# A change to a kernel

A Trainium2 kernel in raw Bass. Each change is traced through the code before it is run; then its result is given, and at the end why.

## The inputs

From the reference program:

~~~python
kernel_name = 'mk_gnn_resnorm_d1_gnn_r64_a62aba'
_drawn_inputs = setup_inputs
def setup_inputs(seed: int=0):
    np.random.seed(seed)
    _w = jnp.asarray
    def _rec_inputs():
        import jax
        import jax.numpy as jnp
        _gk = jax.random.key(seed)
        x = -0.0003713 + 1 * jax.random.normal(jax.random.fold_in(_gk, 1), (100000, 128), jnp.float32)
        src = jax.random.randint(jax.random.fold_in(_gk, 2), (50000,), 0, 100000, jnp.int32)
        dst = jnp.minimum((100000 * jax.random.uniform(jax.random.fold_in(_gk, 3), (50000,)) ** 2.0).astype(jnp.int32), 99999)
        _o = jnp.argsort(dst, stable=True)
        src = src[_o]
        dst = dst[_o]
        edge_attr_64 = 0.000155561 + 1.00019 * jax.random.normal(jax.random.fold_in(_gk, 11), (50000, 64), jnp.float32)
        return (x, src, dst, edge_attr_64)
    x, src, dst, edge_attr_64 = _rec_inputs()
    def _L0_gnn_setup():
        import jax, jax.numpy as jnp
        import numpy as np
        N, E, D, ED = (100000, 9375, 128, 64)
        RMS_EPS = 1.1920929e-07
        DEG_POWER = 0.5
        key = jax.random.key(seed)
        ks = jax.random.split(key, 12)
        s = 0.05
        return {'x': jax.random.normal(ks[0], (N, D), jnp.float32), 'edge_index': jax.random.randint(ks[1], (2, E), 0, N, jnp.int32), 'edge_attr': jax.random.normal(ks[2], (E, ED), jnp.float32), 'W1n': jax.random.normal(ks[3], (D, D), jnp.float32) * s, 'b1n': jnp.zeros((D,), jnp.float32), 'W2n': jax.random.normal(ks[4], (D, D), jnp.float32) * s, 'b2n': jnp.zeros((D,), jnp.float32), 'W1e': jax.random.normal(ks[5], (ED, D), jnp.float32) * s, 'b1e': jnp.zeros((D,), jnp.float32), 'W2e': jax.random.normal(ks[6], (D, D), jnp.float32) * s, 'b2e': jnp.zeros((D,), jnp.float32), 'gin_eps': jnp.float32(0.0), 'rms_w': jnp.ones((D,), jnp.float32)}
    _L0_gnn_all = _L0_gnn_setup()
    _L0_gnn_in = {k: v for k, v in _L0_gnn_all.items() if k in ('W1n', 'b1n', 'W2n', 'b2n', 'W1e', 'b1e', 'W2e', 'b2e', 'gin_eps', 'rms_w')}
    del _L0_gnn_all
    return {'x': x, 'src': src, 'dst': dst, 'edge_attr_64': edge_attr_64, 'L0_gnn_W1n': _L0_gnn_in['W1n'], 'L0_gnn_b1n': _L0_gnn_in['b1n'], 'L0_gnn_W2n': _L0_gnn_in['W2n'], 'L0_gnn_b2n': _L0_gnn_in['b2n'], 'L0_gnn_W1e': _L0_gnn_in['W1e'], 'L0_gnn_b1e': _L0_gnn_in['b1e'], 'L0_gnn_W2e': _L0_gnn_in['W2e'], 'L0_gnn_b2e': _L0_gnn_in['b2e'], 'L0_gnn_gin_eps': _L0_gnn_in['gin_eps'], 'L0_gnn_rms_w': _L0_gnn_in['rms_w']}
def setup_inputs(seed=0):
    import zlib
    import numpy as np
    out = dict(_drawn_inputs(seed))
    spreads = {'L0_gnn_b1n': (0.0, 0.413),
     'L0_gnn_b2n': (0.0, 0.1),
     'L0_gnn_b1e': (0.0, 2.0),
     'L0_gnn_b2e': (0.0, 2.0),
     'L0_gnn_rms_w': (1.0, 0.2)}
    factors = {'edge_attr_64': 6.833, 'L0_gnn_W1e': 6.826, 'L0_gnn_W2e': 5.415}
    for name, (base, spread) in spreads.items():
        noise = np.random.default_rng([zlib.crc32(name.encode()), seed]).standard_normal(out[name].shape)
        drawn = base * np.exp(spread * noise) if base else spread * noise
        out[name] = jnp.asarray(drawn.astype(out[name].dtype))
    for name, factor in factors.items():
        out[name] = (out[name] * factor).astype(out[name].dtype)
    return out
~~~

## The kernel

This version passes the check below. Parts that the changes do not touch are left out, as marked.

~~~python
import concourse.bass as bass
from concourse import mybir
from contextlib import ExitStack
class Count:
    def __init__(self, i, per, base, first=1, last=2):
        self.i, self.per, self.base, self.first, self.last = i, per, base, first, last
    def __add__(self, k):
        return Count(self.i, self.per, self.base + k, self.first, self.last)
    def __sub__(self, k):
        return Count(self.i, self.per, self.base - k, self.first, self.last)
    def __mul__(self, k):
        return Count(self.i, self.per * k, self.base * k, self.first, self.last)
# ... lines 13 to 21 left out
def build(nc, x, src, dst, edge_attr, W1n, b1n, W2n, b2n, W1e, b1e, W2e, b2e, gin_eps, rms_w, out):
    f32 = mybir.dt.float32
    bf16 = mybir.dt.bfloat16
    f16 = mybir.dt.float16
    i32 = mybir.dt.int32
    ALU = mybir.AluOpType
    ACT = mybir.ActivationFunctionType
    P = 128
    N, D = x.shape
    E, ED = edge_attr.shape
    RMS_EPS = 1.1920929e-07
    EPS_FLOOR = 1e-12
    LN_EPS = 1e-05
    TB = 4
    W = TB * P
    EQUAL = 7
    T = -(-E // (P * EQUAL * 2 * TB)) * EQUAL * 2 * TB
    TG = T // EQUAL
    TF = TG // 2
    SEG = P * TG
    G = EQUAL + 1
    TILES = [TF, TF] + [TG] * (G - 2)
    FIRST = [sum(TILES[:s]) for s in range(G)]
    ENDS = [sum(TILES[:s + 1]) for s in range(G)]
    START = [P * (T - ENDS[s]) for s in range(G)]
    BATCHES = T // TB
    END_BATCH = [n // TB for n in ENDS]
    PAIRS = BATCHES // 2
    REST = E - START[0]
    FULL_P, LAST_T = REST // TF, REST % TF
    assert 0 < FULL_P < P and 0 < LAST_T and TF % TB == 0 and BATCHES % 2 == 0
    NO_NODE = 2 * N
    XS = 34
# ... lines 55 to 60 stand in the diff
    assert TF % CHUNK == 0 and T % CHUNK == 0
    DR = 4
    JOIN_STEP = 5
    JOIN_AT = 2
    ROWS = FULL_P // 32 * 32
    SKIP = 1000000.0
    BIG = 65536.0
    LOW = 2 * P
    HIGH = -(-N // LOW)
    HIGH += HIGH % 2
    CS = 4
    KEYS_AT, KEYS_TURN_AT, LISTS_AT, TURN_AT, JOINS_AT, OPS = 1, 3, 8, 40, 46, 2
    CHUNK_BITS = 2
    KCH = 1 << CHUNK_BITS
    KEYS = KCH * P
    HIGHS = -(-N // KEYS)
    DIGIT = 2048
    CANDS = -(-E // DIGIT)
    COLS = HIGHS + CANDS
    assert COLS <= W // 2 and 2 * HIGH <= HIGHS * KCH and HIGH <= W and DIGIT * CANDS < 65504
    assert E < 65504 and (N + P) * 2 < 2 ** 24
    NPP = N // P
    NREM = N - NPP * P
    BN = 16
    SPB = BN // TB
    BROWS = BN * P
    BLOCKS = -(-N // BROWS)
    LASTC = (N - (BLOCKS - 1) * BROWS) // P
    assert 0 < LASTC < BN and NREM
    STEPS = SPB * BLOCKS
    XR, AR = 4, 4
    RR, ZR = 4, 16
    OUT_LAG = 6
    OR = 4
# ... lines 95 to 99 left out
    agg_d = nc.dram_tensor("agg_scratch", (N + P, D), f32)
    agg_rows = agg_d[:, :]
    key_d = nc.dram_tensor("src_key_scratch", (T * P,), f16)
    spill_d = nc.dram_tensor("sums_scratch", (P, T, D), f32)
    with ExitStack() as ctx:
        def sb(name, shape, dt=f32):
            return ctx.enter_context(nc.sbuf_tensor(name, shape, dt))
        def sem(name):
            return ctx.enter_context(nc.semaphore(name))
        def sems(name, n):
            return [sem(f"{name}{i}") for i in range(n)]
        ident = sb("ident", [P, P])
# ... lines 112 to 117 left out
        w1e = sb("w1e", [2 * ED, D])
        w2e = sb("w2e", [D, D])
        w1n = sb("w1n", [D, D])
        w2n = sb("w2n", [D, D])
        b1e_c = sb("b1e_c", [D, 1])
        b1n_c = sb("b1n_c", [D, 1])
        rms_b = sb("rms_b", [P, D])
# ... lines 125 to 130 left out
        bias_r = sb("bias_r", [3, 2, D])
        bias_p = sb("bias_p", [3, 3, 2, D], bf16)
        bias = sb("bias", [P, 2, TB, D], bf16)
# ... lines 134 to 136 left out
        joined = sb("joined", [P, G, D])
        thr_i = sb("thr_i", [1, BLOCKS], i32)
        counting = ctx.enter_context(ExitStack())
        def sb(name, shape, dt=f32):
            return counting.enter_context(nc.sbuf_tensor(name, shape, dt))
# ... lines 142 to 147 left out
        def sb(name, shape, dt=f32):
            return listing.enter_context(nc.sbuf_tensor(name, shape, dt))
# ... lines 150 to 152 left out
        def sb(name, shape, dt=f32):
            return ctx.enter_context(nc.sbuf_tensor(name, shape, dt))
        staged = sb("staged", [P, STAGES, CHUNK, D])
        persistent, early = ctx, ctx.enter_context(ExitStack())
        def sb(name, shape, dt=f32):
            return early.enter_context(nc.sbuf_tensor(name, shape, dt))
        xs = sb("xs", [P, XS, TB, D])
        zeros = sb("zeros", [P, BN, D])
# ... lines 161 to 163 left out
        dst_low = sb("dst_low", [P, BATCHES])
# ... lines 165 to 168 left out
        high_b = sb("high_b", [BATCHES, W], f16)
# ... lines 170 to 195 left out
        def sb(name, shape, dt=f32):
            return stepping.enter_context(nc.sbuf_tensor(name, shape, dt))
        steps = sb("steps", [P, CS, TB, LOW], f16)
        stepping.close()
        def sb(name, shape, dt=f32):
            return early.enter_context(nc.sbuf_tensor(name, shape, dt))
        picks = sb("picks", [P, 2, KCH, W], f16)
        summing = early.enter_context(ExitStack())
        def sb(name, shape, dt=f32):
            return summing.enter_context(nc.sbuf_tensor(name, shape, dt))
        oh_hi = sb("oh_hi", [P, CS, TB, HIGH], f16)
        cnt = sb("cnt", [P, 2, HIGH])
        cnt_i = sb("cnt_i", [P, 2, HIGH], i32)
        digit_i = sb("digit_i", [P, 2, HIGH], i32)
        change = sb("change", [P, P])
        corner = sb("corner", [P, 2, P])
        ones_f = sb("ones_f", [P, P])
        rows_b = sb("rows_b", [P, 3, G, P])
        masked = sb("masked", [P, G, P])
        cand_i = sb("cand_i", [P, CANDS], i32)
        cand_part_i = sb("cand_part_i", [P, 2, CANDS], i32)
        cand_key = sb("cand_key", [P, CANDS])
        cand_new = sb("cand_new", [P, CANDS])
        cand_own = sb("cand_own", [P, CANDS])
        cand_len = sb("cand_len", [P, CANDS])
        cand_len_i = sb("cand_len_i", [P, CANDS], i32)
        cand_low_i = sb("cand_low_i", [P, CANDS], i32)
        summing.close()
        def sb(name, shape, dt=f32):
            return early.enter_context(nc.sbuf_tensor(name, shape, dt))
        sums = sb("sums", [P, SUMP, 2 * TB, D])
        picked = sb("picked", [P, 2, TB, COLS], f16)
        weights = sb("weights", [P, 2, TB, D])
        he = sb("he", [P, 2, W])
        msg = sb("msg", [P, 2, TB, D])
        early.close()
# ... lines 232 to 245 stand in the diff
        mean2 = sb("mean2", [P, 2, BN])
        apart2 = sb("apart2", [P, 2, BN])
        within = sb("within", [P, 2, BN])
        between = sb("between", [P, 2, BN])
        total = sb("total", [P, 2, BN])
        variance = sb("variance", [P, 2, BN])
        spread = sb("spread", [P, 2, BN])
        neg_mean = sb("neg_mean", [P, 4, BN])
        offset = sb("offset", [P, 4, BN])
        rstd = sb("rstd", [P, 4, BN])
        ps = [ctx.enter_context(nc.psum_tensor(f"bank{i}", [P, 512], f32)) for i in range(8)]
        src_padded = sem("src_padded")
        dst_padded = sem("dst_padded")
        src_first = sem("src_first")
        src_rest = sem("src_rest")
        dst_in = sem("dst_in")
        tops_in = sem("tops_in")
        thr_ready = sem("thr_ready")
        ea_padded = sem("ea_padded")
        wts_in = sem("wts_in")
        bias_in = sem("bias_in")
        consts = sem("consts")
        ident_s = sem("ident_s")
        zero_set = sem("zero_set")
        agg_zeroed = sems("agg_zeroed", 2)
        dchain = sem("dchain")
        bias_ready = sem("bias_ready")
        iota_set = sem("iota_set")
        dst_set = sem("dst_set")
# ... lines 275 to 294 left out
        xs_in = sems("xs_in", XS)
# ... lines 296 to 302 left out
        deg_picked = sem("deg_picked")
# ... lines 304 to 312 left out
        msg_ready = sem("msg_ready")
        weighed = sem("weighed")
        summed = sem("summed")
        spilled = sems("spilled", 2)
# ... lines 317 to 319 left out
        joined_ready = sem("joined_ready")
        group_done = sem("group_done")
        xn_in = sems("xn_in", XR)
        ag_in = sems("ag_in", AR)
        ag_first = sems("ag_first", SPB)
        out_sent = sems("out_sent", OR)
        cT_done = sem("cT_done")
        cT_ready = sem("cT_ready")
# ... lines 328 to 353 left out
        def at(n):
            return n.value() if isinstance(n, Count) else n
        def need(eng, s, value):
            if isinstance(value, Count):
                assert value.per * value.first + value.base > 0
            if not (isinstance(value, int) and value <= 0):
                eng.wait_ge(s, at(value))
# ... lines 361 to 371 left out
        def run_nodes(eng, step, tail, alone_too=True):
            unroll = SPB * XR
# ... lines 374 to 389 left out
        def live(n, total):
            return not isinstance(n, int) or 0 <= n < total
        def below(m, limit):
            return m < limit if isinstance(m, int) else m.below(limit)
# ... lines 394 to 397 left out
        def late(B):
            return isinstance(B, int) and B >= BLOCKS - 2
        def scaled_steps(n, u, lag, near):
            if not isinstance(n, int) or n < STEPS + 4:
# ... lines 402 to 405 left out
        def block_loads(B, ring):
            return (B // ring + 1 + (isinstance(B, int) and B == BLOCKS - 1)) * 16
        def ag_landed(B, slot):
            return block_loads(B, AR) - 16 * (slot == 0)
        def place(n, u):
            return n // SPB, (u // SPB) % XR, (u // SPB) % AR, (u % SPB) * TB
        ZERO_FIRST, ZERO_THEN = 8, 20
        ZERO_AHEAD = len(agg_zeroed)
        ZERO_TILES = -(-NPP // BN)
# ... lines 415 to 417 left out
        def count_bank(b, j):
            return ps[COUNTS[(2 * b + j // 2) % 3]][:, j % 2 * (W // 2):j % 2 * (W // 2) + COLS]
# ... lines 420 to 425 left out
        def groups_by(b):
            return sum(e <= b for e in END_BATCH)
# ... lines 428 to 431 left out
        def h_bank(f):
            return ps[7 if f else 3][:, 0:W // 2]
# ... lines 434 to 441 left out
        def block_rows(t, B):
            lo, w = (N - BROWS * (B + 1), BN) if B < BLOCKS - 1 else (NREM, LASTC)
            return t[lo:lo + w * P, :].rearrange("(p i) d -> p i d", p=P)
        def store_step(eng, B, o, k):
# ... lines 446 to 448 left out
            eng.dma_start(block_rows(out, B)[:, c:c + w, :], on[:, o, c:c + w, :]).then_inc(out_sent[o], 16)
        @block.sync
        def _(sp):
# ... lines 452 to 463 left out
            def zero(first, last):
                for k in range(first, min(last, ZERO_TILES)):
                    c, w = k * BN, min(BN, NPP - k * BN)
# ... lines 467 to 500 left out
                    if s > 0:
                        rows(0, P, s, t, end - t)
                    else:
                        rows(0, 112, s, t, end - t)
                        rows(112, FULL_P, s, t, end - t)
                        if last_rows(s, t, end):
                            rows(FULL_P, FULL_P + 1, s, t, last_rows(s, t, end))
            def spill(q):
                sp.wait_ge(summed, (q + 1) * 2 * TB)
                need(sp, spilled[q % 2], 16 * (q // 2))
                sp.dma_start(spill_d[:, q * 2 * TB:(q + 1) * 2 * TB, :], sums[:, q % SUMP, :, :]).then_inc(spilled[q % 2], 16)
            sp.wait_ge(high_out, 16)
            sp.wait_ge(ea_padded, 1)
            for q in range(ER):
                row_loads(q)
                edge_loads(q)
            zero(ZERO_THEN, ZERO_TILES)
            sp.dma_start(agg_d[NPP * P:N, :], zeros[0:NREM, 0, :]).then_inc(agg_zeroed[ZERO_TILES % ZERO_AHEAD], 16)
            sp.dma_start(agg_d[N:N + P, :], zeros[:, 0, :]).then_inc(agg_zeroed[(ZERO_TILES + 1) % ZERO_AHEAD], 16)
            for q in range(ER, PAIRS):
                edge_loads(q)
                row_loads(q)
                if q >= SPILL_LAG:
                    spill(q - SPILL_LAG)
            def load_block(tile, slot, whole, B, landed):
                if B == BLOCKS - 1:
                    sp.dma_start(tile[:, slot, 0:LASTC, :], block_rows(whole, B)).then_inc(landed, 16)
                    sp.dma_start(tile[0:NREM, slot, LASTC, :], whole[0:NREM, :]).then_inc(landed, 16)
                else:
                    sp.dma_start(tile[:, slot, :, :], block_rows(whole, B)).then_inc(landed, 16)
# ... lines 531 to 543 stand in the diff
            for q in range(2):
                sp.wait_ge(spilled[q], 16 * len(range(q, PAIRS, 2)))
# ... lines 546 to 551 stand in the diff
                    sp.wait_ge(z_ready, (B - XR + 1) * SPB)
                    load_block(xn, B % XR, x, B, xn_in[B % XR])
                C, o = B - OUT_LAG, (B - OUT_LAG) % OR
                if C == BLOCKS - 1:
                    for k in range(SPB // 2):
                        store_step(sp, C, o, k)
                    sp.wait_ge(fin_dve, 2 * SPB)
                    sp.dma_start(out[0:NREM, :], on[0:NREM, o, LASTC, :]).then_inc(out_sent[o], 16)
                elif C >= 0:
                    sp.wait_ge(fin_ready, (C + 1) * SPB)
                    sp.wait_ge(fin_last, (C + 1) * SPB)
                    if late(C):
                        sp.wait_ge(fin_dve, SPB)
                    sp.dma_start(block_rows(out, C), on[:, o, :, :]).then_inc(out_sent[o], 16)
            for o in range(OR):
                blocks = len(range(o, BLOCKS, OR))
                sp.wait_ge(out_sent[o], 16 * (blocks + SPB * int((BLOCKS - 1) % OR == o)))
        @block.gpsimd
        def _(pool):
            pool.memset(src_x[ROWS:P, 0:TF], 0).then_inc(src_padded, 1)
            pool.wait_ge(src_padded, 1)
            pool.memset(ident[:, :], 0.0).then_inc(consts, 1)
            pool.memset(low_m[:, :], 1.0).then_inc(consts, 1)
            pool.memset(up_m[:, :], 1.0).then_inc(consts, 1)
            pool.iota(iota_i[:, :], pattern=[[1, HIGH]], base=0, channel_multiplier=0).then_inc(consts, 1)
            pool.wait_ge(consts, 3)
            pool.affine_select(out=ident[:, :], in_=ident[:, :], compare_op=ALU.not_equal, fill=1.0, base=0,
                               pattern=[[-1, P]], channel_multiplier=1).then_inc(ident_s, 1)
            pool.iota(key_i[:, :], pattern=[[P, KCH]], base=0, channel_multiplier=1).then_inc(consts, 1)
            for view, groups in zip(runs(gidx_i), GROUPS_OF):
# ... lines 582 to 591 left out
            def gather(t):
                b, j = t // TB, t % TB
                if j == 0 and b >= XS:
                    pool.wait_ge(msg_ready, b - XS + 1)
                if t == TF:
                    pool.wait_ge(src_rest, 16 * (G - 1))
                pool.indirect_dma_start(out=xs[:, b % XS, j, :], out_offset=None, in_=x,
                                        in_offset=bass.IndirectOffsetOnAxis(ap=src_x[:, t:t + 1], axis=0)
                                        ).then_inc(xs_in[b % XS], 16)
            def chunk_scatters(k):
                return 16 * sum(CHUNK - ((c + 1) * CHUNK in ENDS) for c in range(k % STAGES, k + 1, STAGES))
            def reload(k):
                if k >= CHUNKS:
                    return
                for q in range(max(0, ((k + 1) * CHUNK - 1) // (2 * TB) - 1), ((k + 1) * CHUNK - 1) // (2 * TB) + 1):
                    pool.wait_ge(spilled[q % 2], 16 * (q // 2 + 1))
                if k >= STAGES:
                    pool.wait_ge(scattered[k % STAGES], chunk_scatters(k - STAGES))
                pool.dma_start(staged[:, k % STAGES, :, :], spill_d[:, k * CHUNK:(k + 1) * CHUNK, :]
# ... lines 611 to 623 left out
            def join(s):
                last = ENDS[s] // CHUNK - 1
                pool.wait_ge(joined_ready, s + 1)
# ... lines 627 to 639 left out
            for t in range(XS * TB):
# ... lines 641 to 643 left out
            for t in range(XS * TB, T):
# ... lines 645 to 654 left out
            def node_step(n, u):
                m, s = n - 6, (u - 6) % 4
                if live(m, STEPS) and not mixed_alone(m):
                    _, xsl, _, h = place(m, u - 6)
                    pool.wait_ge(rms_ready, at(m + 1))
                    need(pool, z_ready, m - 1)
                    apart(pool, pool_passed)
                    for j in range(TB):
                        last = pool.tensor_scalar(xsc[:, s % 2, j, :], xn[:, xsl, h + j, :], rms[:, s, j:j + 1], 1.0,
                                                  ALU.mult, ALU.mult)
                    last.then_inc(xsc_ready, 1)
                for m, w in scaled_steps(n, u, 18, 15):
                    if ended_alone(m):
                        continue
                    if isinstance(m, int) and m == END_ALONE:
                        pool.wait_ge(fin_ready, END_ALONE)
                    v, B, o, h = w % ZR, m // SPB, (w // SPB) % OR, (w % SPB) * TB
                    tiles = range(TB - 1 if not isinstance(B, int) or B < SPLIT else 2)
                    if isinstance(B, int) and B == BLOCKS - 1:
                        tiles = ()
                    if h == 0:
                        pool.wait_ge(mean_ready, at(B + 1))
                        pool.wait_ge(rstd_ready, at(B + 1))
                        need(pool, out_sent[o], B // OR * 16)
                        apart(pool, pool_passed)
                    for j in tiles:
                        last = pool.tensor_scalar(on[:, o, h + j, :], z[:, v, j, :],
# ... lines 682 to 688 left out
        def _(act):
# ... lines 690 to 711 left out
            for b in range(BATCHES):
# ... lines 713 to 719 left out
                if b == KEYS_AT + 3:
                    act.wait_ge(high_turned, 1)
                    act.activation(high_b[:, :], ps[2][0:BATCHES, :], ACT.Copy).then_inc(high_ready, 1)
            def take_inputs(b, u):
                act.wait_ge(eaT_done, at(b + 1))
                need(act, h_done, b - 1)
                act.activation(eaT[:, u % 2, :], ps[2][:, 0:W // 2], ACT.Copy).then_inc(eaT_ready, 1)
# ... lines 727 to 736 left out
            def edge_step(b):
                m, r = b - 3, (b - 3) % 2
                if b < BATCHES:
                    act.wait_ge(h_done, b + 1)
                    need(act, m_done, b - 1)
                    if b == 0:
                        act.wait_ge(digits_ready, 1)
                    for f in range(2):
                        last = act.activation(he[:, b % 2, :].rearrange("p (a f e) -> p f a e", f=2, e=P)[:, f, :, :],
                                              h_bank(f).rearrange("p (a e) -> p a e", e=P), ACT.Relu, bias=b1e_c[:, 0:1])
                    last.then_inc(h_ready, 1)
                if 0 <= m < BATCHES and r == 0:
                    q = m // 2
                    act.wait_ge(deg_ready, q + 1)
                    need(act, ds_ready, q)
                    act.activation(root[:, :], deg[:, m % DR:m % DR + 2, :].rearrange("p b j -> p (b j)"), ACT.Sqrt
                                   ).then_inc(root_ready, 1)
                    act.wait_ge(root_ready, q + 1)
                    need(act, weighed, m - 2)
                    act.activation(ds[:, q % 2, :], root[:, :], ACT.Copy, scale=eps_inv[:, 0:1]).then_inc(ds_ready, 1)
                if 0 <= m < BATCHES:
                    act.wait_ge(msg_ready, m + 1)
                    act.wait_ge(ds_ready, m // 2 + 1)
                    need(act, summed, (m - 1) * TB)
                    for j in range(TB):
                        last = act.activation(weights[:, r, j, :], msg[:, r, j, :], ACT.Copy,
                                              scale=ds[:, m // 2 % 2, r * TB + j:r * TB + j + 1])
                    last.then_inc(weighed, 1)
                if b + 1 < BATCHES:
                    square_last(b + 1)
                    take_inputs(b + 1, b + 1)
# ... lines 768 to 773 stand in the diff
            act.wait_ge(wts_in, 16 * WEIGHTS)
            square_last(0)
            take_inputs(0, 0)
            pick_last(0)
            for b in range(BATCHES + JOIN_STEP + 1):
                edge_step(b)
            def root_variance(k, c):
                act.wait_ge(variance_ready, at(k + 1))
                need(act, rstd_ready, k - 1)
                act.activation(spread[:, c % 2, :], variance[:, c % 2, :], ACT.Sqrt, bias=ln_eps[:, 0:1],
                               scale=1.0 / D).then_inc(spread_ready, 1)
            def node_step(n, u):
                m, v, s = n - 6, (u - 6) % ZR, (u - 6) % 4
                if live(m, STEPS):
                    act.wait_ge(ssq_ready, at(m + 1))
                    need(act, z_ready, m - 3)
                    act.activation(rms[:, s, :], ssq[:, v // SPB, s * TB:s * TB + TB], ACT.Sqrt, bias=rms_eps[:, 0:1],
                                   scale=1.0 / D).then_inc(rms_ready, 1)
                m, s = n - 2, (u - 2) % 2
                if live(m, STEPS):
                    act.wait_ge(cT_done, at(m + 1))
                    need(act, hn_done, m - 1)
                    act.activation(cT[:, s, :], ps[s][:, :], ACT.Copy).then_inc(cT_ready, 1)
                m, s = n - 3, (u - 3) % 2
                if live(m, STEPS):
                    act.wait_ge(hn_done, at(m + 1))
                    need(act, o_done, m - 1)
                    act.activation(hn[:, s, :], ps[2 + s][:, :], ACT.Relu, bias=b1n_c[:, 0:1]).then_inc(hn_ready, 1)
                k, c = (n - 16) // SPB, ((u - 16) // SPB) % 4
                if u % SPB == 0 and live(k, BLOCKS) and not late(k):
# ... lines 804 to 807 left out
                m, v, s = n - 5, (u - 5) % ZR, (u - 5) % 4
                if live(m, STEPS):
                    act.wait_ge(res_ready, at(m + 1))
                    if s == 0:
                        need(act, variance_ready, m // SPB - 3)
                    for j in range(TB):
                        last = act.activation(squares[:, j, :], res[:, s, j, :], ACT.Square,
                                              accum_out=ssq[:, v // SPB, s * TB + j:s * TB + j + 1])
                    last.then_inc(ssq_ready, 1)
                for m, w in scaled_steps(n, u, 20, 16):
                    v, B, o, h = w % ZR, m // SPB, (w // SPB) % OR, (w % SPB) * TB
                    share = 3 if ended_alone(m) else 1 if not isinstance(B, int) or B < SPLIT else 2 if B < BLOCKS - 2 else 1 if B < BLOCKS - 1 else 2 if m < STEPS - 1 else 0
                    act.wait_ge(offset_ready, at(B + 1))
                    if h == 0:
                        need(act, out_sent[o], B // OR * 16)
                    for j in range(TB - share, TB):
                        last = act.activation(on[:, o, h + j, :], z[:, v, j, :], ACT.Identity,
# ... lines 825 to 829 left out
            for k in range(SPB // 2, SPB):
                store_step(act, BLOCKS - 1, (BLOCKS - 1) % OR, k)
        @block.vector
        def _(dve):
# ... lines 834 to 858 left out
            def make_lists():
# ... lines 860 to 938 left out
                link(dve.tensor_scalar(bias_p[:, 0, :, :], bias_p[:, 0, :, :], ident[0:3, 0:1], None, ALU.mult))
                yield
                for k in range(1, 3):
                    link(dve.scalar_tensor_tensor(bias_p[:, 0, :, :], bias_p[:, k, :, :], ident[0:3, k:k + 1],
                                                  bias_p[:, 0, :, :], ALU.mult, ALU.add))
                    yield
                dve.tensor_copy(bias[0:3, :, :, :], bias_p[:, 0, :, :].unsqueeze(2).to_broadcast([3, 2, TB, D])
                                ).then_inc(bias_ready, 1)
                yield
            def turned(k):
                for first, n in ((0, TB), (TB, G - TB)):
                    yield (slice(first, first + n),
                           ps[ROW_BANKS[k][first // TB]][:, 0:n * P].rearrange("p (g q) -> p g q", q=P))
# ... lines 952 to 1066 left out
            for b in range(BATCHES):
# ... lines 1068 to 1079 left out
            dve.tensor_tensor(change[:, 1:P], ident[:, 1:P], ident[:, 0:P - 1], ALU.subtract)
            dve.tensor_copy(change[:, 0:1], ident[:, 0:1])
            link(dve.memset(corner[:, :, :], 0.0))
            dve.tensor_copy(corner[:, 0, 0:1], ident[:, P - 1:P])
            dve.tensor_scalar(corner[:, 1, 0:1], ident[:, P - 1:P], -1.0, None, ALU.mult)
            dve.wait_ge(counted, BATCHES)
            dve.tensor_copy(cnt[:, 0, :], ps[0][:, 0:HIGH])
            dve.tensor_copy(cnt[:, 1, :], ps[1][:, 0:HIGH]).then_inc(cnt_ready, 1)
# ... lines 1088 to 1096 left out
            dve.tensor_scalar(cand_len_i[:, :], ps[6][:, 0:CANDS], 0.25, None, ALU.add)
            link(dve.tensor_tensor(cand_new[:, :], cand_new[:, :], ps[6][:, 0:CANDS], ALU.mult))
# ... lines 1099 to 1102 left out
            dve.tensor_scalar(cnt_i[:, 0, :], ps[4][:, 0:HIGH], 0.5, 0.25, ALU.mult, ALU.add)
            link(dve.tensor_scalar(cnt_i[:, 1, :], ps[5][:, 0:HIGH], 0.5, 0.25, ALU.mult, ALU.add))
# ... lines 1105 to 1112 left out
            dve.memset(sums[:, SUMP - 1, 2 * TB - 1, :], 0.0)
# ... lines 1114 to 1124 left out
            def floor_degrees(b):
                dve.wait_ge(deg_picked, b + 1)
# ... lines 1127 to 1131 left out
            def sum_tile(b, j):
                t, q, k = b * TB + j, b // 2 % SUMP, b % 2 * TB + j
                if j == 0:
                    dve.wait_ge(weighed, b + 1)
                if k == 0 and b // 2 >= SUMP:
                    dve.wait_ge(spilled[b // 2 % 2], 16 * ((b // 2 - SUMP) // 2 + 1))
                    freed = groups_by(b // 2 * 2 - 2 * SUMP + 2)
                    if freed > groups_by(b // 2 * 2 - 2 * SUMP):
                        dve.wait_ge(tails_summed, freed)
                need(dve, summed, t)
                dve.scalar_tensor_tensor(sums[:, q, k, :], sums[:, (q - (k == 0)) % SUMP, (k - 1) % (2 * TB), :],
                                         cont[:, t:t + 1], weights[:, b % 2, j, :],
                                         ALU.mult, ALU.add).then_inc(summed, 1)
            def messages(b):
                s = b % 2
                dve.wait_ge(xs_in[b % XS], (b // XS + 1) * 16 * TB)
                dve.wait_ge(m_done, b + 1)
                need(dve, weighed, b - 1)
                dve.tensor_tensor(msg[:, s, :, :].rearrange("p j d -> p (j d)"), ps[4 + s][:, :],
                                  xs[:, b % XS, :, :].rearrange("p j d -> p (j d)"), ALU.add).then_inc(msg_ready, 1)
            for b in range(BATCHES + 4):
                picking, found, mixed, adding = b + 1 < BATCHES, 0 <= b - 1 < BATCHES, 0 <= b - 2 < BATCHES, b >= 4
# ... lines 1154 to 1156 left out
                for c in range(3 + TB):
# ... lines 1158 to 1161 left out
                    if found:
                        if c == 0:
                            degree(b - 1, 2)
                        if c == 1:
                            degree(b - 1, 3).then_inc(deg_picked, 1)
# ... lines 1167 to 1170 left out
                    if b < BATCHES:
# ... lines 1172 to 1179 left out
            dve.tensor_copy(ps[6][:, :].rearrange("p (j d) -> p j d", d=D),
                            rms_b[:, :].unsqueeze(1).to_broadcast([P, TB, D])).then_inc(w_set, 1)
            dve.wait_ge(w_set, 1)
            def invert_spread(k, c):
                dve.wait_ge(spread_ready, at(k + 1))
                need(dve, fin_last, (k - 3) * SPB)
                dve.reciprocal(rstd[:, c, :], spread[:, c % 2, :]).then_inc(rstd_ready, 1)
            def set_offset(k, c):
                dve.wait_ge(rstd_ready, at(k + 1))
                dve.tensor_tensor(offset[:, c, :], neg_mean[:, c, :], rstd[:, c, :], ALU.mult
                                  ).then_inc(offset_ready, 1)
            def part_means(k, c):
                dve.wait_ge(parts_ready, at(k + 1))
# ... lines 1193 to 1197 left out
            def sum_parts(k, c):
                dve.wait_ge(between_ready, at(k + 1))
                dve.tensor_tensor(total[:, c % 2, :], between[:, c % 2, :], within[:, c % 2, :], ALU.add
                                  ).then_inc(total_ready, 1)
            def set_variance(k, c):
                dve.wait_ge(total_ready, at(k + 1))
# ... lines 1204 to 1210 left out
            def node_step(n, u):
                m, s = n - 4, (u - 4) % RR
                if live(m, STEPS):
                    _, xsl, _, h = place(m, u - 4)
                    dve.wait_ge(o_done, at(m + 1))
                    need(dve, ssq_ready, m - RR + 1)
                    need(dve, q_ready, m - RR + 1)
                    dve.tensor_tensor(res[:, s, :, :].rearrange("p j d -> p (j d)"), ps[4 + s % 2][:, :],
                                      xn[:, xsl, h:h + TB, :].rearrange("p j d -> p (j d)"),
# ... lines 1220 to 1223 left out
                if u % SPB == 0 and live(k, BLOCKS):
                    dve.wait_ge(stats_ready, at((k + 1) * SPB))
# ... lines 1226 to 1229 left out
                m, s = n - 7, (u - 7) % RR
                if live(m, STEPS):
                    dve.wait_ge(res_ready, at(m + 1))
                    need(dve, z_ready, m)
                    dve.tensor_tensor(ps[7][:, :], res[:, s, :, :].rearrange("p j d -> p (j d)"), ps[6][:, :],
                                      ALU.mult).then_inc(q_ready, 1)
                m, v = n - 8, (u - 8) % ZR
                if live(m, STEPS):
                    dve.wait_ge(z_ready, at(m + 1))
# ... lines 1239 to 1246 left out
                if u % SPB == 1 and live(k, BLOCKS) and not late(k):
                    invert_spread(k, c)
                    if isinstance(k, int) and k == BLOCKS - 3:
                        set_offset(k, c)
                k, c = (n - 18) // SPB, ((u - 18) // SPB) % 4
                if u % SPB == 2 and live(k, BLOCKS) and not late(k) and not (isinstance(k, int) and k == BLOCKS - 3):
# ... lines 1253 to 1255 left out
                m, v = n - 7, (u - 7) % ZR
                if live(m, STEPS) and mixed_alone(m):
                    _, xsl, _, h = place(m, u - 7)
                    dve.wait_ge(rms_ready, at(m + 1))
                    dve.wait_ge(q_ready, at(m + 1))
                    need(dve, fin_ready, m - ZR + 1)
                    need(dve, fin_last, m - ZR + 1)
                    for j in range(TB):
                        last = dve.scalar_tensor_tensor(z[:, v, j, :], xn[:, xsl, h + j, :], rms[:, v % 4, j:j + 1],
                                                        ps[7][:, j * D:(j + 1) * D], ALU.mult, ALU.add)
                    last.then_inc(z_ready, 1)
                if live(m, STEPS) and not mixed_alone(m):
                    dve.wait_ge(xsc_ready, at(m + 1 - MIX_ALONE))
                    dve.wait_ge(q_ready, at(m + 1))
                    need(dve, fin_ready, m - ZR + 1)
                    need(dve, fin_last, m - ZR + 1)
                    dve.tensor_tensor(z[:, v, :, :].rearrange("p j d -> p (j d)"), ps[7][:, :],
                                      xsc[:, v % 2, :, :].rearrange("p j d -> p (j d)"), ALU.add).then_inc(z_ready, 1)
                chain(n, u, 12, 0, True, sum_parts)
                m, v = n - 18, (u - 18) % ZR
                if live(m, STEPS) and ended_alone(m):
                    B, o, h = m // SPB, (v // SPB) % OR, (v % SPB) * TB
                    if h == 0:
                        dve.wait_ge(rstd_ready, at(B + 1))
                        need(dve, out_sent[o], B // OR * 16)
                    dve.tensor_scalar(on[:, o, h, :], z[:, v, 0, :], neg_mean[:, v // SPB, h:h + 1],
                                      rstd[:, v // SPB, h:h + 1], ALU.add, ALU.mult).then_inc(fin_ready, 1)
                m, v = n - 16, (u - 16) % ZR
                if late(m // SPB) and m < STEPS:
                    B, o, h = m // SPB, ((u - 16) // SPB) % OR, ((u - 16) % SPB) * TB
                    dve.wait_ge(rstd_ready, B + 1)
                    need(dve, out_sent[o], B // OR * 16)
                    for j in (0, 1) if B == BLOCKS - 1 else (2,):
                        last = dve.tensor_scalar(on[:, o, h + j, :], z[:, v, j, :],
# ... lines 1290 to 1292 left out
            for q in range(2):
                dve.wait_ge(spilled[q], 16 * len(range(q, PAIRS, 2)))
            run_nodes(dve, node_step, 16)
        @block.tensor
        def _(pe):
            def count_step(b):
                s = b % CS
                for j in range(TB):
                    pe.wait_ge(high_hot, b * TB + j + 1)
                    pe.wait_ge(steps_ready, b * (TB - 1) + min(j + 1, TB - 1))
                    first, end = b == 0 and j == 0, b == BATCHES - 1 and j == TB - 1
                    for half in range(2):
                        last = pe.matmul(ps[half][:, 0:HIGH], steps[:, s, j, half * P:(half + 1) * P], oh_hi[:, s, j, :],
                                         start=first, stop=end)
                last.then_inc(counted, 1)
            def turn_rows():
                pe.wait_ge(high_ready, 1)
                pe.wait_ge(ends_ready, 1)
                for k in range(3):
                    for s in range(G):
                        last = pe.transpose(ps[ROW_BANKS[k][s // TB]][:, s % TB * P:(s % TB + 1) * P], rows_b[:, k, s, :],
                                            ident[:, :])
                last.then_inc(ends_turned, 1)
            def turn_keys():
                pe.wait_ge(ident_s, 1)
                pe.wait_ge(src_cols, 1)
                for j in range(TB):
                    last = pe.transpose(ps[2][0:BATCHES, j * P:(j + 1) * P],
                                        src_key[:, :].rearrange("p (b j) -> p j b", j=TB)[:, j, :], ident[:, :])
                last.then_inc(high_turned, 1)
            for b in range(BATCHES):
# ... lines 1324 to 1329 left out
            pe.matmul(ps[6][:, 0:CANDS], ones_f[:, :], cand_own[:, :], start=True, stop=True).then_inc(cand_summed, 1)
            def pick_counts(b, s, half):
# ... lines 1332 to 1334 left out
                need(pe, first_picked if half else deg_picked, b if half else b - 1)
                for tile in range(half * TB // 2, (half + 1) * TB // 2):
                    for c in range(KCH):
                        last = pe.matmul(count_bank(b, tile), picks[:, s, c, tile * P:(tile + 1) * P], digits[:, c, :],
                                         start=c == 0, stop=c == KCH - 1)
                last.then_inc(second_counted if half else first_counted, 1)
            def turn_inputs(b, u):
                pe.wait_ge(ea_in[b // 2 % ER], ea_loaded(b))
                for j in range(0, TB, 2):
                    last = pe.transpose(ps[2][:, j // 2 * P:(j // 2 + 1) * P],
                                        ea[:, b // 2 % ER, b % 2 * TB + j:b % 2 * TB + j + 2, :].rearrange("p t d -> p (t d)"),
                                        ident[:, :])
                last.then_inc(eaT_done, 1)
            def edge_step(b, u):
                s, r = u % 2, (u - 1) % 2
                if live(b, BATCHES):
                    pe.wait_ge(eaT_ready, at(b + 1))
                    need(pe, h_ready, b)
                    need(pe, joined_ready, groups_by(b - 1 - JOIN_STEP))
                    for f in range(2):
                        last = pe.matmul(h_bank(f), w1e[f * ED:(f + 1) * ED, :], eaT[f * ED:(f + 1) * ED, s, :],
                                         start=True, stop=True)
                    last.then_inc(h_done, 1)
                if live(b + 1, BATCHES):
                    turn_inputs(b + 1, u + 1)
                if live(b, BATCHES):
                    pick_counts(b, s, 0)
                if live(b - 1, BATCHES):
                    need(pe, msg_ready, b - 2)
                    pe.matmul(ps[4 + r][:, :], ones_b[:, :], bias[:, 0, :, :].rearrange("p j d -> p (j d)"),
                              start=True, stop=False)
                    pe.wait_ge(h_ready, at(b))
                    for j in range(TB):
# ... lines 1368 to 1374 stand in the diff
            def join_tails(s, b):
                q, k = (ENDS[s] - 1) // (2 * TB) % SUMP, (ENDS[s] - 1) % (2 * TB)
                pe.wait_ge(summed, ENDS[s])
                pe.wait_ge(h_ready, min(b + 1, BATCHES))
                pe.matmul(ps[3][:, 0:D], same[:, s, :], sums[:, q, k, :], start=True, stop=True
                          ).then_inc(tails_summed, 1)
            pe.wait_ge(consts, 12)
            pe.wait_ge(bias_ready, 1)
            pe.wait_ge(lists_ready, 1)
            turn_inputs(0, 0)
            pe.wait_ge(cnt_ready, 1)
            pe.matmul(ps[4][:, 0:HIGH], change[:, :], cnt[:, 0, :], start=True, stop=False)
            pe.matmul(ps[4][:, 0:HIGH], corner[:, 0, :], cnt[:, 1, :], start=False, stop=True)
            pe.matmul(ps[5][:, 0:HIGH], change[:, :], cnt[:, 1, :], start=True, stop=False)
            pe.matmul(ps[5][:, 0:HIGH], corner[:, 1, :], cnt[:, 0, :], start=False, stop=True).then_inc(cnt_turned, 1)
# ... lines 1390 to 1398 stand in the diff
                    need(pe, res_ready, m - 1)
                    pe.matmul(ps[4 + s][:, :], ones_b[:, :], bias[:, 1, :, :].rearrange("p j d -> p (j d)"),
                              start=True, stop=False)
                    pe.wait_ge(hn_ready, at(m + 1))
                    for j in range(TB):
                        last = pe.matmul(ps[4 + s][:, j * P:(j + 1) * P], hn[:, s, j * P:(j + 1) * P], w2n[:, :],
                                         start=False, stop=j == TB - 1)
                    last.then_inc(o_done, 1)
# ... lines 1407 to 1417 stand in the diff
                        pe.wait_ge(ag_in[asl], at(ag_landed(B, asl)))
                    for j in range(TB):
                        last = pe.matmul(ps[s][:, j * P:(j + 1) * P], ag[:, asl, h + j, :], ident[:, :],
                                         is_transpose=True, start=False, stop=j == TB - 1)
# ... lines 1422 to 1427 stand in the diff
            run_nodes(pe, node_step, 4)
_INS = ['x', 'src', 'dst', 'edge_attr_64', 'L0_gnn_W1n', 'L0_gnn_b1n', 'L0_gnn_W2n', 'L0_gnn_b2n', 'L0_gnn_W1e',
        'L0_gnn_b1e', 'L0_gnn_W2e', 'L0_gnn_b2e', 'L0_gnn_gin_eps', 'L0_gnn_rms_w']
def kernel(**inputs):
    import numpy as _np
    import concourse.bacc as _bacc
    from concourse import mybir as _mybir
    from concourse.bass_utils import run_bass_kernel_spmd as _run
    nc = _bacc.Bacc("TRN2", target_bir_lowering=False, num_devices=1)
    arrays, args = {}, []
    for name in _INS:
        a = _np.asarray(inputs[name])
        a = _np.ascontiguousarray(a.reshape(a.shape or (1,)))
        arrays[f"in_{name}"] = a
        args.append(nc.dram_tensor(f"in_{name}", a.shape, _mybir.dt.from_np(a.dtype), kind="ExternalInput").ap())
    out = nc.dram_tensor("out_0", arrays["in_x"].shape, _mybir.dt.float32, kind="ExternalOutput").ap()
    build(nc, *args, out)
    r = _run(nc, [arrays], core_ids=[0])
    return r.results[0]["out_0"]
~~~

## The check

Each version is built for the chip and then run in the instruction-level simulator with its race detector on. The run must end, and the outputs must be finite and agree with the reference within bounds. A version can fail by a data race, a semaphore race, a deadlock, NaN or inf, wrong values, a read of memory that it has not written, or a refusal by the build. The simulator fills memory that was never written with NaN and refuses most reads of bytes that still belong to an earlier tile.

## Change 1, to the kernel above

~~~diff
--- before.py
+++ after.py
@@ -55,6 +55,7 @@
     ER = 4
     SUMP = 4
     SPILL_LAG = 7
+    ACT_SPILLS = 2
     CHUNK = 14
     STAGES = 3
     CHUNKS = T // CHUNK
@@ -232,14 +233,14 @@
         def sb(name, shape, dt=f32):
             return persistent.enter_context(nc.sbuf_tensor(name, shape, dt))
         xn = sb("xn", [P, XR, BN, D])
-        on = sb("on", [P, OR, BN, D])
-        res = sb("res", [P, RR, TB, D])
         ag = sb("ag", [P, AR, BN, D])
-        z = sb("z", [P, ZR, TB, D])
         cT = sb("cT", [P, 2, W])
         hn = sb("hn", [P, 2, W])
+        res = sb("res", [P, RR, TB, D])
+        squares = sb("squares", [P, TB, D])
         xsc = sb("xsc", [P, 2, TB, D])
-        squares = sb("squares", [P, TB, D])
+        on = sb("on", [P, OR, BN, D])
+        z = sb("z", [P, ZR, TB, D])
         ssq = sb("ssq", [P, 4, BN])
         rms = sb("rms", [P, 4, TB])
         stats = sb("stats", [P, 2, BN, 6])
@@ -531,13 +532,14 @@
             sp.wait_ge(msg_ready, 2 * XS + SPB * XR)
             for B in range(XR):
                 load_block(xn, B, x, B, xn_in[B])
-            for q in range(PAIRS - SPILL_LAG, PAIRS):
+            for q in range(PAIRS - SPILL_LAG, PAIRS - ACT_SPILLS):
                 spill(q)
             sp.wait_ge(thr_ready, 1)
             def wait_for_groups(B):
                 groups = sp.value_load(thr_i[0:1, B:B + 1], min_val=16, max_val=16 * G)
                 sp.wait_ge(group_done, groups)
             wait_for_groups(0)
+            sp.wait_ge(msg_ready, 2 * XS + SPB * (XR + 1))
             for h in range(SPB):
                 sp.dma_start(ag[:, 0, h * TB:(h + 1) * TB, :], block_rows(agg_d, 0)[:, h * TB:(h + 1) * TB, :]
                              ).then_inc(ag_first[h], 16)
@@ -546,6 +548,8 @@
             for B in range(BLOCKS + OUT_LAG):
                 if 0 < B < BLOCKS:
                     need(sp, cT_done, (B - AR + 1) * SPB)
+                    if B == 1:
+                        sp.wait_ge(msg_ready, BATCHES)
                     wait_for_groups(B)
                     load_block(ag, B % AR, agg_d, B, ag_in[B % AR])
                 if XR <= B < BLOCKS:
@@ -768,6 +772,12 @@
                     pick_last(b + 1)
                 if b - JOIN_STEP in END_BATCH:
                     s = END_BATCH.index(b - JOIN_STEP)
+                    if s == G - 1:
+                        for q in range(PAIRS - ACT_SPILLS, PAIRS):
+                            act.wait_ge(summed, (q + 1) * 2 * TB)
+                            need(act, spilled[q % 2], 16 * (q // 2))
+                            act.dma_start(spill_d[:, q * 2 * TB:(q + 1) * 2 * TB, :], sums[:, q % SUMP, :, :]
+                                          ).then_inc(spilled[q % 2], 16)
                     act.wait_ge(tails_summed, s + 1)
                     act.activation(joined[:, s, :], ps[3][:, 0:D], ACT.Copy).then_inc(joined_ready, 1)
             act.wait_ge(eps_ready, 1)
@@ -1368,7 +1378,7 @@
                         last = pe.matmul(ps[4 + r][:, j * P:(j + 1) * P], he[:, r, j * P:(j + 1) * P], w2e[:, :],
                                          start=False, stop=j == TB - 1)
                     last.then_inc(m_done, 1)
-                if b - JOIN_STEP in END_BATCH:
+                if b - JOIN_STEP in END_BATCH[:G - 1]:
                     join_tails(END_BATCH.index(b - JOIN_STEP), b)
                 if live(b, BATCHES):
                     pick_counts(b, s, 1)
@@ -1390,9 +1400,16 @@
             pe.wait_ge(wts_in, 16 * WEIGHTS)
             for b in range(BATCHES + JOIN_STEP + 1):
                 edge_step(b, b)
+            pe.wait_ge(deg_picked, BATCHES)
+            def turn_nodes(m, s, B, xsl, h):
+                pe.wait_ge(xn_in[xsl], at(block_loads(B, XR)))
+                need(pe, cT_ready, m - 1)
+                for j in range(TB):
+                    pe.matmul(ps[s][:, j * P:(j + 1) * P], xn[:, xsl, h + j, :], ident[:, :], is_transpose=True,
+                              start=j == 0, stop=False)
+            turn_nodes(0, 0, 0, 0, 0)
+            join_tails(G - 1, BATCHES)
             pe.wait_ge(msg_ready, BATCHES)
-            pe.wait_ge(deg_picked, BATCHES)
-            pe.wait_ge(joined_ready, G)
             def node_step(n, u):
                 m, s = n - 4, (u - 4) % 2
                 if live(m, STEPS):
@@ -1407,11 +1424,8 @@
                 m, s = n - 1, (u - 1) % 2
                 if live(m, STEPS):
                     B, xsl, asl, h = place(m, u - 1)
-                    pe.wait_ge(xn_in[xsl], at(block_loads(B, XR)))
-                    need(pe, cT_ready, m - 1)
-                    for j in range(TB):
-                        pe.matmul(ps[s][:, j * P:(j + 1) * P], xn[:, xsl, h + j, :], ident[:, :], is_transpose=True,
-                                  start=j == 0, stop=False)
+                    if not (isinstance(m, int) and m == 0):
+                        turn_nodes(m, s, B, xsl, h)
                     if isinstance(m, int) and m < SPB:
                         pe.wait_ge(ag_first[m], 16)
                     else:
@@ -1422,6 +1436,8 @@
                     last.then_inc(cT_done, 1)
                 m, s = n - 2, (u - 2) % 2
                 if live(m, STEPS):
+                    if isinstance(m, int) and m == 1:
+                        pe.wait_ge(joined_ready, G)
                     pe.wait_ge(cT_ready, at(m + 1))
                     need(pe, hn_ready, m - 1)
                     pe.matmul(ps[2 + s][:, :], w1n[:, :], cT[:, s, :], start=True, stop=True).then_inc(hn_done, 1)
~~~

### Trace

1. Diff in order.
 - `ACT_SPILLS = 2`: a new constant.
 - SBUF order: xn, ag, cT, hn, res, squares, xsc, on, z. Same shapes, one duplicate `squares` line moved.
 - SP spills stop at `PAIRS - ACT_SPILLS`. A `msg_ready` wait is added before the `ag` slot 0 loads, and one at B == 1.
 - ACT issues the last two spills from `sums`, incrementing `spilled`.
 - PE `edge_step` no longer does the last join.
 - PE tail: `deg_picked` wait, `turn_nodes(0)` into ps[0], `join_tails(G-1)` into ps[3], then `msg_ready`. The wait on `joined_ready` moves.
 - PE `node_step`: the m = 0 turn is skipped; at m = 1 `joined_ready` is waited before the ps[3] matmul.

2. Constants. E = 50000 gives T = 392, TG = 56, TF = 28, G = 8. ENDS = 28, 56, 112, 168, 224, 280, 336, 392; END_BATCH = 7, 14, 28, 42, 56, 70, 84, 98; BATCHES = 98, PAIRS = 49. N = 100000 gives BLOCKS = 49, STEPS = 196.

3. New SBUF map, bytes per partition from the base shared with `xs`. `xs` is 34 slots of 2048 = 69632; `zeros` runs 69632–77824. xn is 0–32768 (xs slots 0–15), ag 32768–65536 (slots 16–31), cT 65536–69632 (slots 32, 33), hn 69632–73728 (half of zeros), res to 81920, squares to 83968, xsc to 88064, on to 120832, z to 153600. The old total was also 153600, so `ssq` and later do not move and space is unchanged.

4. Does the `ag` slot 0 load overwrite live gathers? It covers xs slots 16–19, last used by batches 84–87 (b % 34). `sp.wait_ge(msg_ready, 2 * XS + SPB * (XR + 1))` is 68 + 20 = 88, and `messages(87)` gives the 88th increment. Slot 1 needs batches 88–91, slot 2 92–95, slot 3 96 and 97. `if B == 1: sp.wait_ge(msg_ready, BATCHES)` is 98 and precedes them all on SP. The counts match exactly.

5. Are cT and hn written too early? cT covers batches 66 and 67; ACT has waited `msg_ready` 98 in `edge_step(100)`. hn covers zeros, which DMAs read to clear `agg_d`. hn follows cT_done, ag_first, and SP's `group_done` wait, hence scatters into the cleared rows. The pool's `agg_zeroed` wait is in left-out lines; the old `res` lay on these same bytes (65536–73728), behind the same chain, so the dependence is not new.

6. res, squares, xsc, on and z may overlay `sums`, whose spills now partly come from ACT. DVE still executes `dve.wait_ge(spilled[q], 16 * len(range(q, PAIRS, 2)))` before `run_nodes`: 25 and 24 DMAs, counting ACT's two. res and z are DVE writes after it. squares waits `res_ready`, xsc `rms_ready`, on `rstd_ready`/`offset_ready`: all downstream of res. The PE read of sums in the last join precedes every `o_done` in PE program order, and DVE waits `o_done` before res. PE matmuls complete in program order by the Trainium skill's TensorE page.
 Other early arrays under 73728–106496 were formerly overwritten by ag loads, early in the node phase; the new writers there come no earlier than `o_done` 1, itself after ag block 0. Above that, old z, cT, hn, xsc and squares held the range to 153600; the new z waits for more.

7. `spilled` now has two issuing queues. Can increments mix? q = 47 by ACT: `need(act, spilled[1], 16 * 23)`; earlier odd pairs 1..45 are 23. q = 48: `16 * 24`, with even pairs 0..46 being 24. So at most one DMA per semaphore is in flight. This matters because the skill's DMA page says two in-flight DMAs sharing a semaphore can satisfy a wait early; here that cannot occur. SP's first and middle spills are unchanged, its last is q = 46.

8. Does the ACT spill read finished rows? `act.wait_ge(summed, (q + 1) * 2 * TB)` is 384 and 392. sums slots 3 and 0 are then final; no pair 49 overwrites them. `spill_d` columns 376–391 are reloaded by pool behind spilled counts `16 * (q // 2 + 1)`.

9. Deadlock around ACT at b = 103? It waits summed 392. DVE reaches batch 97's sum at loop b = 101, needing weighed 98 (ACT b = 100, already past) and spilled[0] ≥ 16·23, for q = 44, which SP issues. The `tails_summed` wait at pair 48 compares groups_by(90) = 7 with groups_by(88) = 7, so none. SP's q = 46 needs summed 376. ACT issues its spills before waiting `tails_summed` 8, so SP's full spilled wait clears without that join. No cycle here.

10. PE tail. `deg_picked` 98 comes from DVE loop b = 98, needing PE's counts of batch 97, already issued. `turn_nodes(0, 0, 0, 0, 0)` waits xn_in[0] ≥ 16; SP loads it after msg_ready 84, which needs nothing from this PE tail. `cT_ready` -1 is skipped. Then `join_tails(7, 98)` waits summed 392 and h_ready min(99, 98) = 98. All come from DVE and ACT independently.

11. Is ps[0] free at `turn_nodes(0)`? The count banks rotate over three. `pick_counts` reuses a half-1 bank from batch b-2 when `deg_picked` ≥ b-1, so `deg_picked` marks count reads as finished. COUNTS itself is left out; the other banks visible in edges are 2, 3, 4, 5, 7. With 98 all count reads are covered, including ps[1] at m = 1. Message reads of ps[4]/ps[5] still run, on other banks, and the first write there in nodes stays after `msg_ready` 98.

12. The ps[0] group stays open while the join writes ps[3] with start=True. By the PSUM page, first_mm clears only its own bank, so ps[0] bits survive and the ag transposes at m = 0 add onto xn's. At n = 1 the m = 0 turn is skipped and `ag_first[0]` follows; s is 0 in both. m is an int there, as the existing `m < SPB` test also requires.

13. ps[3]: before join 7, h_ready 98 covers ACT's h reads; join 6 was issued at b = 89 and `joined_ready` ≥ 7 was needed at b = 90. After it, the first ps[3] node write is m = 1, preceded by `pe.wait_ge(joined_ready, G)`. m = 0 uses ps[2], whose last ACT read is behind eaT_ready 98. ACT copies join 7 before its node phase, so that wait can be met.

14. Weighing. No fault appears in placement, counts, semaphores or order. The riskiest access is the ACT-queue read of `sums` under memory that res, xsc, on or z take over; DVE's full `spilled` wait closes it. Residual doubt lies in the left-out lines. The forecast is a pass.

Verdict before the run: it passes the check (chance of passing: 88 in 100).

### Result

The version passed the check.

## Why change 1 passed

A near version failed with a data race:

~~~text
RaceCondition: Single-core race (core 0)
WRITE(cT) without proper synchronization with prior op READ(sums) that updates spilled1 to 384, but this WRITE only waited on spilled1 >= 368. The prior op is SDMA packets on HWDGE queue of Activation (qActDynamicHW) engines 0,1,2,3,4,5,6,7,8,9,10,11,12,13,14,15 (#10 on engine 0).
Prior Instruction I-7091 : ACT DMACopy wait:S[spilled1]>=368 out=[dt.float32@sums_scratch_set+48128:[[50176, 128], [1, 1024]]] in=[dt.float32@sums_set+3072:[[4096, 128], [1, 1024]]] queue=qActDynamicHW mode=Copy oob_is_err=True cce_op=AluOpType.bypass single_packet=False ant_dge_precooked=True  update:S[spilled1]+=16
[cut]
~~~

From that version to this one:

~~~diff
--- before.py
+++ after.py
@@ -235,11 +235,11 @@
         xn = sb("xn", [P, XR, BN, D])
         ag = sb("ag", [P, AR, BN, D])
-        on = sb("on", [P, OR, BN, D])
-        res = sb("res", [P, RR, TB, D])
-        z = sb("z", [P, ZR, TB, D])
         cT = sb("cT", [P, 2, W])
         hn = sb("hn", [P, 2, W])
+        res = sb("res", [P, RR, TB, D])
+        squares = sb("squares", [P, TB, D])
         xsc = sb("xsc", [P, 2, TB, D])
-        squares = sb("squares", [P, TB, D])
+        on = sb("on", [P, OR, BN, D])
+        z = sb("z", [P, ZR, TB, D])
         ssq = sb("ssq", [P, 4, BN])
         rms = sb("rms", [P, 4, TB])
~~~

The risk lies in the two spills moved to ACT: `act.dma_start(...)` only queues a read of `sums`, and ACT runs on. In the near version `cT` followed `on`, `res` and `z`, at bytes 139264–143360 from the shared base. The message shows that this met slot 3 of `sums` (pair 47, `sums_set+3072`). ACT then wrote `cT` having waited only `spilled1 >= 368`, which that spill's own `need` supplies; completion is 384.

This version puts `cT` at 65536–69632, over `xs` slots 32 and 33, whose last batches, 66 and 67, are finished. The named overlap bounds the start of `sums` between 122880 and 131072. `on` ends at 120832, so of the reordered tiles only `z` (120832–153600) covers `sums`. DVE writes `z` after `dve.wait_ge(spilled[q], 16 * len(range(q, PAIRS, 2)))`, which demands 400 and 384.

The kernel before the change also had `cT` at 139264. There SP issued every spill before the `ag_first` loads that `cT` depends on, likely what protected it: by the DMA skill page, a later descriptor's completion on the same queue and engine means earlier ones finished reading. The deciding rule, from the message, is that bytes under a DMA's source may be rewritten only after its completion count is waited for, unless something else, such as a later load on the same queue, shows that the read has finished.

The trace in hindsight. The forecast was right. Step 6 decided it: it noted that spills "now partly come from ACT" and closed `res` and `z` with DVE's full `spilled` wait. Step 3's map and step 5 place `cT` on finished `xs` slots, which is what the near version lacked. Step 6 left open which tiles cover `sums`; the message narrows that to `z` among the reordered ones.

No step that the forecast rests on is false. Two remarks are inexact: in step 1 the `squares` line is moved, and the diff holds no duplicate; in step 6 `o_done` 1 follows only the `ag_first` waits of m = 0 to 2, three quarters of ag block 0, which does not change the conclusion.

Step 5 rested on the left-out `agg_zeroed` lines, step 9 on the unprinted summing call in DVE's loop, and step 11 on the left-out `COUNTS`. The pass settles the `zeros` overlap and the count banks for this simulator run; chip behaviour is not run.

To carry over. When a spill moves to another engine's DMA queue, recompute which later tile lies on its source bytes, and check that each writer of that tile follows a wait for the spill's full completion count. An order that the old queue gave through later loads does not move with it.
